# A change to a kernel

A Trainium2 kernel in raw Bass. Each change is traced through the code before it is run; then its result is given, and at the end why.

## The inputs

The reference program's inputs, by name, type and shape:

~~~text
x: float32 [1250, 1024]
src: int32 [40000]
dst: int32 [40000]
L0_gnn_W1: float32 [1024, 1500]
L0_gnn_b1: float32 [1500]
L0_gnn_W2: float32 [1500, 1024]
L0_gnn_b2: float32 [1024]
L0_ffn_W: float32 [1024, 1024]
L0_ffn_Wp: float32 [256, 1024]
L0_ffn_bp: float32 [256]
L0_ffn_sim: float32 [256, 4]
L0_ffn_temp: float32 [1]
L0_ffn_Wd0: float32 [1, 1024]
L0_ffn_Wu0: float32 [1024, 1]
L0_ffn_Wd1: float32 [2, 1024]
L0_ffn_Wu1: float32 [1024, 2]
L0_ffn_Wd2: float32 [4, 1024]
L0_ffn_Wu2: float32 [1024, 4]
L0_ffn_Wd3: float32 [8, 1024]
L0_ffn_Wu3: float32 [1024, 8]
~~~

## The kernel

This version passes the check below. Parts that the changes do not touch are left out, as marked.

~~~python
from contextlib import ExitStack
from math import ceil, floor, sqrt
import numpy as np
import concourse.bass as bass
from concourse import mybir
ALU = mybir.AluOpType
ACT = mybir.ActivationFunctionType
F32 = mybir.dt.float32
F16 = mybir.dt.float16
I32 = mybir.dt.int32
AX_X = mybir.AxisListType.X
P = 128
N = 1250
D = 1024
MID = 1500
E = 40000
PROJ = 256
RANKS = (1, 2, 4, 8)
NEXP = len(RANKS)
R = sum(RANKS)
PD = PROJ + R
CLAMP_MAX = float(np.log(1.0 / 0.01))
NT = -(-N // P)
FT = D // P
MT = -(-MID // P)
W = 16
NWIN = NT * P // W
SUP = 2 * W
NSUP = NT * P // SUP
SPT = P // SUP
KEYS = NT * W
NCH = -(-E // P)
CG = -(-NCH // P)
CROWS = CG * P
DSPLIT = [(0, 417), (417, 417), (834, 416)]
MIDP = MT * P
HALF = MIDP // 2
GP = 96
X_SCALE = 1024.0
ONE_PAIR = float(np.ones(2, np.float16).view(np.float32)[0])
T1_SCALE = 8.0
KG = 7
KRING = 4 * KG
SRING = 7 * KG
SLOTS = MT + 1
NG = -(-NCH // KG)
SPAN = 13
SKEYS = SPAN * NT
OVER = (SPAN - 1) * NT
OWN = SUP * NT
WBANK, WBANKS = 4, 4
WSLOTS = [1] * NWIN
WFIRST = list(range(NWIN + 1))
NSLOT = NWIN
def rows(t, n):
    return min(P, n - t * P)
REACH, REACH_0 = 4.8 / sqrt(E), 0.1 * P / E
BELOW, ABOVE, ROUND = 1.5, 0.5, 0.25
def chunk_ends():
    low, high = [], []
    for c in range(NCH):
        u = min((c + 1) * P / E, 1.0)
        a = REACH * sqrt(max(u - u * u, 1e-6)) + REACH_0
        low.append(max(0, ceil(N * max(u - a, 0.0) ** 2 - BELOW - ROUND)))
        high.append(min(N - 1, floor(N * (u + a) ** 2 + ABOVE + ROUND)))
    return low, high
LOW, HIGH = chunk_ends()
assert all((1 + sum(LOW[c] <= d <= HIGH[c] for c in range(NCH))) * P + 1 <= 2048 for d in range(N))
FIRST_CHUNK = [max(c for c in range(NCH) if LOW[c] < SUP * (u + 1)) for u in range(NSUP)]
LAST_CHUNK = [min(c for c in range(NCH) if HIGH[c] >= SUP * u) for u in range(NSUP)]
MARKS = sorted({c for c in range(NCH) if c % KG == 0 or c in LAST_CHUNK}, reverse=True)
def marks_to(c):
    return sum(1 for e in MARKS if e >= c)
def step_of(c):
    return NG - 1 - c // KG
def ended(u):
    return step_of(LAST_CHUNK[u])
FSLOT = 16
FBUFS = 3
NF = -(-NCH // FSLOT)
AHEAD = 2
def by_step(pairs):
    out = {NG: []}
    for step, item in pairs:
        out.setdefault(min(step, NG), []).append(item)
    return out
def by_vector(u):
    return u % 3 == 0 if u >= NSUP // 2 else u % 2 == 0
def taken_before(u, vector):
    return sum(1 for v in range(u, NSUP) if by_vector(v) == vector)
TAKE_V_AT = by_step((ended(u) + KRING // KG, u) for u in range(NSUP - 1, -1, -1) if by_vector(u))
TAKE_A_AT = by_step((ended(u) + 1, u) for u in range(NSUP - 1, -1, -1) if not by_vector(u))
JOIN_AT = by_step((ended(u) + 2, u) for u in range(NSUP - 2, -1, -1))
TAIL = 1
STATS_AT = by_step((3 + 2 * i, NT - 1 - i) for i in range(NT))
POOL_LO = 4
BATCHES = ((6, 10), (3, 6), (1, 3))
DEG_AT = by_step((ended(SPT * g) + 5, g) for g in range(NT - 1, 0, -1))
FACTOR_AT = {ended(SPT * b[0]) + 5: b for b in BATCHES}
VAL_AT = by_step((ended(SPT * b0) + 6 + b1 - 1 - g, g) for b0, b1 in BATCHES for g in range(b1 - 1, b0 - 1, -1))
HI_AT = by_step((ended(SPT * b0) + 8 + b1 - 1 - g, g) for b0, b1 in BATCHES for g in range(b1 - 1, b0 - 1, -1))
LO_AT = by_step((ended(SPT * b0) + 9 + 2 * (b1 - 1 - g), g) for b0, b1 in BATCHES
                for g in range(b1 - 1, max(b0, POOL_LO) - 1, -1))
SQ_A = 4
SIM_LATER = 5
SQ1_AT = {0: range(SQ_A, SQ_A + 4), 1: range(SQ_A + 4, SQ_A + 8), 2: range(SQ_A + 8, 2 * FT)}
W1_AT = {f: range(*v) for f, v in {3: (0, 3), 4: (3, 8), 5: (8, 12), 6: (12, 16)}.items()}
W2_AT = {7: (0, 1, 2), 8: (3, 4, 5), 9: (6, 7, 8), 10: (9, 10), 11: (11,)}
def build(nc, x, src_rows, dst_rows, ranges, line, member, W1, b1, W2, b2, WT, WpdT, bp, simT, temp, WuT, out):
    with ExitStack() as ctx:
        def sb(name, shape, dt):
            return ctx.enter_context(nc.sbuf_tensor(name, shape, dt))
        def sem(name):
            return ctx.enter_context(nc.semaphore(name))
        adj = sb("adj", [P, NT, NT * P], F16)
        arena2 = sb("arena2", [P, 2 * NT * D + NT * NT * P], F16)
        arena3 = sb("arena3", [P, SLOTS * 2048], F16)
        arena4 = sb("arena4", [P, 2 * NT * D], F16)
        class Carve:
            def __init__(self, arena, size):
                self.arena, self.at, self.size = arena, 0, size
            def take(self, n, dt=F16):
                words = n * (2 if dt != F16 else 1)
                v = self.arena[:, self.at:self.at + words]
                self.at += words
                assert self.at <= self.size, (self.at, self.size)
                return v if dt == F16 else v.bitcast(dt)
        A2, A3, A4 = 2 * NT * D + NT * NT * P, SLOTS * 2048, 2 * NT * D
        adj_flat = adj[:, :, :].rearrange("p t d -> p (t d)")
        pr = adj_flat[:, 0:2 * NT * PROJ].bitcast(F32).rearrange("p (t n) -> p t n", t=NT)
        extra = [adj_flat[:, 2 * NT * PROJ + 2 * D * i:2 * NT * PROJ + 2 * D * (i + 1)].bitcast(F32) for i in range(3)]
        c = Carve(arena2, A2)
        xs_hi = c.take(NT * D).rearrange("p (t f) -> p t f", t=NT)
        xs_lo = c.take(NT * D).rearrange("p (t f) -> p t f", t=NT)
        adj_rest = c.take(NT * NT * P).rearrange("p (t d) -> p t d", t=NT)
        c = Carve(arena2, A2)
        c.take(2 * NT * D)
        feat_words = c.take(FBUFS * FSLOT * P)
# ... lines 139 to 151 left out
        yT_lo = c.take(FT * NT * P).rearrange("p (k d) -> p k d", k=FT)
        wpd_lo = c.take(FT * PD + 8)[:, 0:FT * PD].rearrange("p (k n) -> p k n", k=FT)
        at = c.at
        rest2 = c.take(NT * NT * P).rearrange("p (t d) -> p t d", t=NT)
        c.at = at
        w_hi = c.take(FT * D).rearrange("p (k n) -> p k n", k=FT)
        c = Carve(arena4, A4)
        src_hot = c.take(SRING * P).rearrange("p (s n) -> p s n", s=SRING)
        at = c.at
        key_hot = c.take(KRING * SKEYS).rearrange("p (g s n) -> p g s n", s=KG, n=SKEYS)
        carry = c.take(NSUP * OVER).rearrange("p (u n) -> p u n", u=NSUP)
        feat = c.take(3 * CROWS).rearrange("p (j k e) -> p j k e", j=CG, k=3)
        keys = c.take(2 * CROWS).rearrange("p (h j e) -> p h j e", h=2, j=CG)
        slot_key = c.take(NG * KG * 2).rearrange("p (s two) -> p s two", two=2)
        key_iota = c.take(KEYS)
        place_row = c.take(NG * KG, I32)
        key_col = c.take(CROWS, F32)
        src_col = c.take(CROWS, F32)
        c = Carve(arena4, A4)
        c.take(at)
        dst_i, src_i, max_i, diff_i, up_i, low_i, sq_i = (c.take(CROWS, I32).rearrange("p (j e) -> p j e", j=CG)
                                                          for _ in range(7))
        key_slow = arena4[:, at:at + KEYS]
        c = Carve(arena4, A4)
        t1T = [c.take(FT * N).rearrange("p (k d) -> p k d", k=FT) for _ in range(2)]
        c = Carve(arena4, A4)
        z = [c.take(NT * D).rearrange("p (t f) -> p t f", t=NT) for _ in range(2)]
        c = Carve(arena4, A4)
        w_lo = c.take(FT * D).rearrange("p (k n) -> p k n", k=FT)
        g_rows = c.take(NT * GP).rearrange("p (t r) -> p t r", t=NT)
        gT = c.take(NT * P).rearrange("p (t d) -> p t d", t=NT)
# ... lines 183 to 188 left out
        stage = sb("stage", [P, 2, D], F32)
        junk = sb("junk", [P, D], mybir.dt.bfloat16)
        val = sb("val", [P, 2, 512], F32)
        row_bc = sb("row_bc", [P, 1280], F32)
        sim_bc = row_bc[:, 0:D].rearrange("p (e n) -> p e n", e=NEXP)
        bp_bc = row_bc[:, D:D + PROJ]
        ident = sb("ident", [P, P], F32)
        big16 = sb("big16", [P, 2 * P + 2], F16)
        ident16 = big16[:, P:2 * P]
        next_row, corner = big16[:, P + 1:2 * P + 1], big16[:, 1:P + 1]
        minus16 = sb("minus16", [P, P], F16)
        ones = sb("ones", [P, P], F32)
        ones16 = sb("ones16", [P, 2], F16)
        line16 = sb("line16", [P, P], F16)
        win_key = sb("win_key", [P, NWIN], F32)
        flag_i = sb("flag_i", [1, 2], I32)
        ends16 = sb("ends16", [P, 2 * CG], F16)
        place16 = sb("place16", [P, CG + 1], F16)
        ends_i = sb("ends_i", [P, 4 * CG], I32)
        cols = sb("cols", [P, 256], F32)
        used_cols = [0]
        def col(n):
            used_cols[0] += n
            assert used_cols[0] <= 256
            return cols[:, used_cols[0] - n:used_cols[0]]
# ... lines 214 to 224 left out
        b1c, b1s = col(MT), col(MT)
        small = sb("small", [P, 320], F32)
        used_small = [0]
        def sm(n):
            used_small[0] += n
            assert used_small[0] <= 320
            return small[:, used_small[0] - n:used_small[0]]
        w1_ss, w2_ss, w_ss, wpd_ss = sm(2 * FT), sm(MT), sm(FT), sm(FT)
        t1_ss, h_ss = sm(3 * FT), sm(3 * MT)
# ... lines 234 to 239 left out
        Z_, G_ = B1_, T1_
        C_H, C_P, C_B, C_L = range(4)
        gate = sb("gate", [P, 13, NT, NEXP], F32)
# ... lines 243 to 246 left out
        psum = ctx.enter_context(nc.psum_tensor("psum", [P, 8 * 512], F32))
        bank = [psum[:, i * 512:(i + 1) * 512] for i in range(8)]
        score = [psum[:, i * 512:(i + 2) * 512] for i in (0, 2)]
        rest_dram = nc.dram_tensor("adj_rest_dram", (P, NT * NT * P), F16, kind="Internal").ap()
        S = {}
        class Sems:
            def __getitem__(self, name):
                if name not in S:
                    S[name] = sem(name)
                return S[name]
        S_ = Sems()
# ... lines 258 to 263 left out
            def __init__(self, eng, s):
                self.eng, self.s, self.n = eng, S_[s], 0
            def __call__(self, ins):
                self.n += 1
                ins.then_inc(self.s, 1)
                self.eng.wait_ge(self.s, self.n)
# ... lines 270 to 284 left out
        at_buffer, before = [], []
# ... lines 286 to 292 left out
        def loaded(eng, i):
            b, number = at_buffer[i]
            eng.wait_ge(stage_in[b], 16 * number)
            return buffers[b]
        def stage_freed(eng, i):
            if loads[i][0] == "sq":
                eng.wait_ge(S_["stage_sq"], squares[i + 1])
            else:
                eng.wait_ge(S_["stage_lo"], i + 1 - squares[i + 1])
        def places(a, k, c0):
            if a == "W1":
                v = arena3[:, :].rearrange("p (s h k n) -> p s h k n", s=SLOTS, h=2, k=FT)
                q = slice(1 + c0 // P, 1 + (c0 + HALF) // P)
                return v[:, q, 0, k, :], v[:, q, 1, k, :], W1_
            if a == "W2":
                return w2_slot[k][:, 0, :], w2_slot[k][:, 1, :], W2_
            if a == "Wpd":
                return wpd_hi[:, k, :], wpd_lo[:, k, :], PD_
            return w_hi[:, k, :], w_lo[:, k, :], WW_
        def invert_root(eng, link, square, out, tmp, power=None, root=None):
            if root is None:
                link(eng.tensor_tensor(out, square, power, ALU.pow))
            else:
                link(eng.reciprocal(out, root))
            link(eng.tensor_tensor(tmp, out, out, ALU.mult))
            link(eng.tensor_tensor(tmp, tmp, square, ALU.mult))
            link(eng.tensor_scalar(tmp, tmp, -0.5, 1.5, ALU.mult, ALU.add))
            link(eng.tensor_tensor(out, out, tmp, ALU.mult))
        def scales(eng, link, c):
            link(eng.tensor_tensor(xscale[:, c], isd[:, c], rstd[:, c], ALU.mult))
            link(eng.tensor_scalar(xscale[:, c], xscale[:, c], X_SCALE, None, ALU.mult))
            return eng.tensor_tensor(xbias[:, c], xscale[:, c], nmean[:, c], ALU.mult)
        def wbank(u):
            return bank[WBANK + u % WBANKS]
        def own_part(b):
            return b[:, OVER:OVER + OWN].rearrange("p (d t) -> p t d", t=NT)
        def adj_window(u):
            return adj[:, :, bass.ds(u * SUP, SUP)]
        def rest_window(u):
            return adj_rest[:, :, bass.ds(u * SUP, SUP)]
        def slow_window(b):
            return b[:, 0:OWN].rearrange("p (d t) -> p t d", t=NT)
        NCONST = 7
        block = ctx.enter_context(nc.Block())
        @block.sync
        def _(sp):
            sp.dma_start(dst_i[:], dst_rows.rearrange("(j p) e -> p j e", p=P)).then_inc(S_["dst_in"], 16)
            sp.dma_start(src_i[:], src_rows.rearrange("(j p) e -> p j e", p=P)).then_inc(S_["src_in"], 16)
            sp.dma_start(line16[:], line).then_inc(S_["line_in"], 16)
            def load_x(t):
                m = rows(t, N)
                sp.dma_start(x_raw[0:m, t, :], x[t * P:t * P + m, :]).then_inc(x_in[t], 16)
            def load_features(q):
                r = (NF - 1 - q) * FSLOT
                for k in (2, 0, 1):
                    sp.dma_start(feat_rows[k:k + 1, q % FBUFS, :], feat[r % P:r % P + FSLOT, r // P, k, :])\
                        .then_inc(feat_in[q % FBUFS], 16)
            def load(i):
                kind, a, k, c0, n = loads[i]
                b = at_buffer[i][0]
                if before[i] is not None:
                    stage_freed(sp, before[i])
                elif b >= 2:
                    sp.wait_ge(S_["o_mm"], NT)
                m = rows(k, nrows[a])
                sp.dma_start(buffers[b][0:m, 0:n], dram[a][k * P:k * P + m, c0:c0 + n])\
                    .then_inc(stage_in[b], 16)
            load_x(NT - 1)
            load_x(NT - 2)
            sp.wait_ge(S_["feat_ones"], 1)
            sp.wait_ge(S_["feat_made_a"], 2)
            sp.wait_ge(S_["feat_made_v"], 1)
            for q in range(FBUFS):
                load_features(q)
            for t in range(NT - 3, -1, -1):
                load_x(t)
            for i in range(2):
                load(i)
            sp.wait_ge(S_["flag_set"], 1)
            bad = sp.value_load(flag_i[0:1, 0:1], min_val=0, max_val=P)
            with sp.If(bad == 0):
                for q in range(FBUFS, NF):
                    sp.wait_ge(S_["score_made"], step_of(FSLOT * (NF - 1 - (q - FBUFS))) + 1)
                    load_features(q)
            with sp.Else():
                sp.wait_ge(S_["flag_set"], 1)
            second_x = [i for i, l in enumerate(loads) if l[:2] == ("split", "Wpd")][2]
            for i in range(2, len(loads)):
                if i == second_x:
                    sp.wait_ge(S_["z_mm"], NT)
                    for t in range(NT):
                        m = rows(t, N)
                        sp.dma_start(x2[0:m, t, :], x[t * P:t * P + m, :]).then_inc(xr_in[t], 16)
                load(i)
        @block.gpsimd
        def _(gp):
# ... lines 389 to 395 left out
            for o, v in ((ones16[:], 1.0), (ones[:], 1.0), (place16[:], 0.0)):
                gp.memset(o, v).then_inc(S_["consts"], 1)
            gp.wait_ge(S_["cleared"], 1)
            rlink = Link(gp, "link_r")
            rlink(gp.iota(number, [[P, CG]], base=1, channel_multiplier=1, allow_small_or_imprecise_dtypes=True))
# ... lines 401 to 403 left out
            rlink(gp.tensor_scalar(reach, reach, 1e-6, None, ALU.max))
            gp.wait_ge(S_["cleared"], 5)
            rlink(gp.tensor_tensor(low_end, reach, minus_half[:, 0, 0:CG], ALU.pow))
            rlink(gp.tensor_tensor(reach, reach, low_end, ALU.mult))
# ... lines 408 to 419 left out
            for o, pattern in ((win_key[:], [[KEYS, NWIN]]),):
                gp.iota(o, pattern, base=0, channel_multiplier=0,
                        allow_small_or_imprecise_dtypes=True).then_inc(S_["consts"], 1)
            gp.wait_ge(S_["cleared"], 7)
            gp.dma_start(b1c, b1).then_inc(S_["b1_in"], 16)
            def source_lo(g):
                m = rows(g, N)
                gp.wait_ge(S_["xhi_made"], NT - g)
                gp.tensor_tensor(xs_lo[0:m, g, :], x_raw[0:m, g, :], xs_hi[0:m, g, :], ALU.subtract)\
                    .then_inc(S_["xlo_made"], 1)
            def x_val(g):
                m = rows(g, N)
                gp.tensor_scalar(x_raw[0:m, g, :], x_raw[0:m, g, :], xscale[0:m, g:g + 1], xbias[0:m, g:g + 1],
                                 ALU.mult, ALU.add).then_inc(S_["xval_made"], 1)
            def factors(glink, g0, g1):
                n, c = g1 - g0, slice(g0, g1)
                gp.wait_ge(S_["bn_made"], NT - (g0 if g0 >= 3 else 0))
                gp.wait_ge(S_["degree_out"], NT - g0)
                glink(gp.tensor_scalar(degv[:, c], degv[:, c], 1.0, None, ALU.max))
                invert_root(gp, glink, xsq[:, :, c], xinv[:, :, c], ntmp[:, :, 0:n], minus_half[:, :, 0:n])
                glink(scales(gp, glink, c))
                if g0 == TAIL:
                    t = slice(0, TAIL)
                    invert_root(gp, glink, xsq[:, 0, t], xinv[:, 0, t], ntmp[:, 0, t], minus_half[:, 0, t])
            def join(u):
                gp.wait_ge(S_["adj_v"], taken_before(u, True))
                gp.wait_ge(S_["adj_a"], taken_before(u, False))
                a = adj[:, :, u * SUP + SUP - SPAN + 1:u * SUP + SUP]
                gp.tensor_tensor(a, a, carry[:, u + 1, :].rearrange("p (d t) -> p t d", t=NT), ALU.add)\
                    .then_inc(S_["joined"], 1)
# ... lines 450 to 506 left out
            for j in range(2):
                c = slice(j * 512, (j + 1) * 512)
                gp.wait_ge(S_["res_made"], NT + j)
                gp.dma_start(out[t * P:t * P + m, c], res[t % 2][0:m, c]).then_inc(out_done[t % 2], 16)
            gp.wait_ge(out_done[(t + 1) % 2], 16 * (NT // 2))
            gp.wait_ge(out_done[t % 2], 16 * (NT // 2 + 1))
        @block.vector
        def _(dve):
            V = nc.vector
            link = Link(dve, "link_v")
            V.memset(cols[:], 0.0).then_inc(S_["cleared"], 1)
            dve.wait_ge(S_["cleared"], 1)
            V.memset(pair_one, ONE_PAIR).then_inc(S_["cleared"], 1)
            for o, v in ((eps_c, 1e-5), (minus_half, -0.5), (xsq, 1.0)):
                V.memset(o, v).then_inc(S_["cleared"], 1)
            for o in (small[:], gate[:]):
                V.memset(o, 0.0).then_inc(S_["cleared"], 1)
            dve.wait_ge(S_["dst_in"], 16)
            link(V.scalar_tensor_tensor(max_i, dst_i, float(NWIN * W), dst_i, ALU.is_lt, ALU.mult))
            V.tensor_reduce(cmax, max_i, AX_X, ALU.max)
            link(V.tensor_reduce(cmin, dst_i, AX_X, ALU.min))
            V.tensor_copy(ends16[:], ends).then_inc(S_["ends_made"], 1)
            dve.wait_ge(S_["src_in"], 16)
            V.tensor_scalar(low_i, src_i, P - 1, None, ALU.bitwise_and).then_inc(S_["sources_cut"], 1)
            dve.wait_ge(S_["sources_cut"], 1)
            V.tensor_tensor(sq_i, low_i, low_i, ALU.mult).then_inc(S_["sources_cut"], 1)
            V.tensor_scalar(over13, cmax, float(SPAN - 1), None, ALU.subtract)
            V.tensor_copy(ends_i[:, 0:CG], cmax)
            V.tensor_scalar(up_i, src_i, P.bit_length() - 1, None, ALU.logical_shift_right)
            dve.wait_ge(S_["sources_cut"], 2)
            dve.wait_ge(S_["feat_made_a"], 1)
# ... lines 538 to 560 left out
            def x_val(g):
                m = rows(g, N)
                V.tensor_scalar(x_raw[0:m, g, :], x_raw[0:m, g, :], xscale[0:m, g:g + 1], xbias[0:m, g:g + 1],
                                ALU.mult, ALU.add).then_inc(S_["xval_made_v"], 1)
            def source_lo(g):
                m = rows(g, N)
                dve.wait_ge(S_["xhi_made"], NT - g)
                V.tensor_tensor(xs_lo[0:m, g, :], x_raw[0:m, g, :], xs_hi[0:m, g, :], ALU.subtract)\
                    .then_inc(S_["xlo_made_v"], 1)
            def x_stats(t, link):
                m = rows(t, N)
                dve.wait_ge(x_in[t], 16)
                for j in range(2):
                    ins = V.bn_stats(stats[0:m, 6 * j:6 * j + 6], x_raw[0:m, t, j * 512:(j + 1) * 512])
                link(ins)
                link(V.bn_aggr(mv[0:m, :], stats[0:m, :].rearrange("p (a b) -> p a b", a=2)))
                V.tensor_scalar(nmean[0:m, t:t + 1], mv[0:m, 0:1], -1.0, None, ALU.mult)
                V.tensor_scalar(xsq[0:m, 0, t:t + 1], mv[0:m, 1:2], 1e-5, None, ALU.add).then_inc(S_["bn_made"], 1)
            def isd_diagonals(q):
                j = 2 - q
                if q < 2:
                    dve.wait_ge(S_["xval_made"], NT - SPT * j)
                else:
                    dve.wait_ge(S_["bcast_made"], 1)
                for i in range(4 * j, min(4 * j + 4, NT)):
                    ins = V.tensor_scalar(val[:, q % 2, (i % 4) * P:(i % 4 + 1) * P], ident[:], isd[:, i:i + 1],
                                          None, ALU.mult)
                ins.then_inc(S_["diag_made"], 1)
            def short_path():
# ... lines 590 to 598 left out
                def take(u):
                    dve.wait_ge(S_["mains_done"], marks_to(LAST_CHUNK[u]))
                    ins = V.tensor_copy(adj_window(u), own_part(wbank(u)))
                    if u:
                        ins = V.tensor_copy(carry[:, u, :], wbank(u)[:, 0:OVER])
                    ins.then_inc(S_["adj_v"], 1)
                for st in range(NG):
# ... lines 606 to 608 left out
                    if st >= KRING // KG:
                        dve.wait_ge(S_["mains_done"], marks_to(KG * (NG - 1 - (st - KRING // KG))))
                    for u in TAKE_V_AT.get(st, ()):
                        take(u)
# ... lines 613 to 626 left out
            def long_path():
# ... lines 628 to 638 left out
                with dve.Fori(0, NWIN) as w:
                    with dve.Fori(0, NCH) as c:
                        dve.wait_ge(S_["slow_used"], w * NCH + c + 1)
                        V.tensor_scalar(src_hot[:, 0, :], key_iota[:, 0:P], src_col[:, bass.ds(c, 1)], None,
                                        ALU.is_equal)
# ... lines 644 to 688 left out
            def split_lo(i):
                kind, a, k, c0, n = loads[i]
                m = rows(k, nrows[a])
                dve.wait_ge(S_["stage_hi"], i + 1 - squares[i + 1])
                hi, lo, p = places(a, k, c0)
                src = buffers[at_buffer[i][0]][0:m, 0:n]
                if a == "W1":
                    src = src.rearrange("p (s n) -> p s n", n=P)
                V.scalar_tensor_tensor(lo[0:m], src, pw[0:m, p:p + 1], hi[0:m], ALU.mult, ALU.subtract)\
                    .then_inc(S_["stage_lo"], 1)
            def norms_ready(n):
                dve.wait_ge(S_["norm_done"], n)
            def t1_val(i):
                f, (n0, n) = i // 3, DSPLIT[i % 3]
                if i % 3 == 0:
                    dve.wait_ge(S_["t1_mm"], f + 1)
                if i == 0:
                    dve.wait_ge(S_["bcast_used"], 3)
                if i >= 2:
                    dve.wait_ge(S_["t1_lo"], i - 1)
                V.tensor_tensor(val[:, i % 2, 0:n], bank[3 * (f % 2) + i % 3][:, 0:n], row_bc[:, n0:n0 + n], ALU.mult)\
                    .then_inc(S_["t1_val"], 1)
            def t1_lo(i):
                f, (n0, n) = i // 3, DSPLIT[i % 3]
                dve.wait_ge(S_["t1_hi"], i + 1)
                V.tensor_tensor(t1T[1][:, f, n0:n0 + n], val[:, i % 2, 0:n], t1T[0][:, f, n0:n0 + n], ALU.subtract)\
                    .then_inc(S_["t1_lo"], 1)
# ... lines 716 to 801 left out
            def yT_lo_tile(t):
                m = rows(t, N)
                for j in range(2):
                    dve.wait_ge(S_["yt_hi"], 2 * t + j + 1)
                    V.tensor_tensor(yT_lo[:, 4 * j:4 * j + 4, t * P:t * P + m],
                                    bank[6 + j][:, :].rearrange("p (k d) -> p k d", k=4)[:, :, 0:m],
                                    yT_hi[:, 4 * j:4 * j + 4, t * P:t * P + m], ALU.subtract)\
                        .then_inc(S_["yt_lo"], 1)
# ... lines 810 to 826 left out
            def sim_products(t):
                m = rows(t, N)
                dve.wait_ge(S_["p_val"], t + 1)
                for e in range(NEXP):
                    if t:
                        dve.wait_ge(S_["dots_made"], NEXP * (t - 1) + e + 1)
                    V.tensor_tensor_reduce(out=scratch[0:m, e, :], in0=pr[0:m, t, :], in1=sim_bc[0:m, e, :],
                                           scale=1.0, scalar=0.0, op0=ALU.mult, op1=ALU.add,
                                           accum_out=dots[0:m, t, e:e + 1]).then_inc(S_["dots_made"], 1)
# ... lines 836 to 860 left out
            def each(v):
                return v.unsqueeze(2).to_broadcast([P, NT, NEXP])
# ... lines 863 to 923 left out
        def _(act):
            A = nc.scalar.activation
            link = Link(act, "link_a")
            last_note = [None]
            def note_free():
                if last_note[0]:
                    act.wait_ge(S_[last_note[0][0]], last_note[0][1])
            def noted(name, value):
                last_note[0] = (name, value)
            def square(i):
                kind, a, k, c0, n = loads[i]
                m = rows(k, nrows[a])
                ss = {"W1": w1_ss, "W2": w2_ss, "W": w_ss, "Wpd": wpd_ss}[a]
                q = 2 * k + c0 // HALF if a == "W1" else k
                src = loaded(act, i)
                note_free()
                A(junk[0:m, 0:n], src[0:m, 0:n], ACT.Square, accum_out=ss[0:m, q:q + 1])\
                    .then_inc(S_["stage_sq"], 1)
                noted("stage_sq", squares[i + 1])
            def add_up(q, v):
                note_free()
                last_note[0] = None
                return A(junk[:, 0:v.shape[1]], v, ACT.Copy, accum_out=sums[:, q:q + 1])
            def norm(n, q0, q1):
                act.wait_ge(S_["norm_sum"], n)
                A(norms[:, q0:q1], bank[7][:, 0:q1 - q0], ACT.Sqrt).then_inc(S_["norm_done"], 1)
            def split_hi(i):
                kind, a, k, c0, n = loads[i]
                m = rows(k, nrows[a])
                hi, lo, p = places(a, k, c0)
                src = loaded(act, i)[0:m, 0:n]
                if a == "W1":
                    src = src.rearrange("p (s n) -> p s n", n=P)
                A(hi[0:m], src, ACT.Copy, scale=pw[0:m, p:p + 1]).then_inc(S_["stage_hi"], 1)
            def degree_out(g, d):
                act.wait_ge(S_["deg_done"], NT - g)
                if g < TAIL:
                    A(last_root[:, g:g + 1], d, ACT.Sqrt)
                A(degv[:, g:g + 1], d, ACT.Copy).then_inc(S_["degree_out"], 1)
            def source_hi(g):
                m = rows(g, N)
                if g >= TAIL:
                    act.wait_ge(S_["xval_made"], NT - g)
                else:
                    act.wait_ge(S_["xval_made_v"], TAIL - g)
                A(xs_hi[0:m, g, :], x_raw[0:m, g, :], ACT.Copy).then_inc(S_["xhi_made"], 1)
            def take(u):
                act.wait_ge(S_["mains_done"], marks_to(LAST_CHUNK[u]))
                A(adj_window(u), own_part(wbank(u)), ACT.Copy)
                A(carry[:, u, :], wbank(u)[:, 0:OVER], ACT.Copy).then_inc(S_["adj_a"], 1)
            def take_rest(u, from_bank, number):
                act.wait_ge(S_["sub_done"], number)
                A(rest_window(u), slow_window(from_bank), ACT.Copy).then_inc(S_["rest_made"], 1)
            act.wait_ge(S_["cleared"], 5)
            A(warm, eps_c, ACT.Sqrt)
            words = feat_words.bitcast(F32)
            A(words, pair_one.to_broadcast([P, FBUFS * FSLOT * P // 2]), ACT.Copy).then_inc(S_["feat_ones"], 1)
            act.wait_ge(S_["sources_cut"], 1)
            A(feat[:, :, 0, :], low_i, ACT.Square).then_inc(S_["feat_made_a"], 1)
            A(feat[:, :, 2, :], low_i, ACT.Copy).then_inc(S_["feat_made_a"], 1)
            act.wait_ge(S_["places_turned"], 1)
            A(place_row[0:1, :], bank[5][0:1, 0:NG * KG], ACT.Copy, scale=2.0).then_inc(S_["places_made"], 1)
            act.wait_ge(S_["flag_set"], 1)
            bad = act.value_load(flag_i[0:1, 0:1], min_val=0, max_val=P)
            with act.If(bad == 0):
                def source_hots(st):
                    g = NG - 1 - st
                    n = min(KG, NCH - KG * g)
                    if st >= SRING // KG:
                        act.wait_ge(S_["mains_done"], marks_to(KG * (NG - 1 - (st - SRING // KG))))
                    act.wait_ge(S_["score_made"], st + 1)
                    q = KG * st % SRING
                    A(src_hot[:, q:q + n, :].rearrange("p s n -> p (s n)"), score[st % 2][:, 0:n * P], ACT.Relu)\
                        .then_inc(S_["src_made"], 1)
                    for t in DEG_AT.get(st, ()):
                        degree_out(t, score[st % 2][:, KG * P + t:KG * P + t + 1])
                act.wait_ge(S_["turned"], 1)
                act.wait_ge(S_["slot_keys_v"], 1)
                A(slot_key[:, 0:2 * P, :], bank[4][:, 0:2 * P].unsqueeze(2).to_broadcast([P, 2 * P, 2]), ACT.Copy)\
                    .then_inc(S_["slot_keys_a"], 1)
                for g in range(AHEAD):
                    source_hots(g)
                for st in range(NG):
                    for u in TAKE_A_AT.get(st, ()):
                        take(u)
                    if st + AHEAD < NG:
                        source_hots(st + AHEAD)
                    for g in HI_AT.get(st, ()):
                        source_hi(g)
                for u in TAKE_A_AT[NG]:
                    take(u)
                for g in HI_AT[NG]:
                    source_hi(g)
                for i in range(2):
# ... lines 1018 to 1023 left out
            with act.Else():
# ... lines 1025 to 1027 left out
                with act.Fori(0, NT) as g:
                    for j in range(SPT):
                        act.wait_ge(S_["win_done"], SPT * g + j + 1)
                        A(adj_window(SPT * g + j), slow_window(bank[j]), ACT.Copy).then_inc(S_["slow_taken"], 1)
                        take_rest(SPT * g + j, bank[j], SPT * g + j + 1)
                for i in range(2):
# ... lines 1034 to 1042 left out
            for q in range(3):
                j = 2 - q
                act.wait_ge(S_["bcast_made"], q + 1)
                n = min(512, NT * P - 512 * j)
                A(row_bc[:, 512 * j:512 * j + n], bank[7 - q % 2][:, 0:n], ACT.Copy, scale=T1_SCALE / X_SCALE)\
                    .then_inc(S_["bcast_used"], 1)
            n1 = [i for i, l in enumerate(loads) if l[0] == "split" and l[1] == "W1"]
            for f in range(FT):
                for j in range(3):
                    i, (n0, n) = 3 * f + j, DSPLIT[j]
                    act.wait_ge(S_["t1_val"], i + 1)
                    A(t1T[0][:, f, n0:n0 + n], val[:, i % 2, 0:n], ACT.Copy).then_inc(S_["t1_hi"], 1)
                    act.wait_ge(S_["t1_hi"], i + 1)
                    note_free()
# ... lines 1057 to 1079 left out
            for mt in range(MT):
# ... lines 1081 to 1085 left out
                for j in range(3):
# ... lines 1087 to 1089 left out
                    A(val[0:m, i % 2, 0:n], bank[3 * (mt % 2) + j][0:m, 0:n], ACT.Relu, bias=b1s[0:m, mt:mt + 1],
                      scale=coef[0:m, C_H:C_H + 1]).then_inc(S_["h_val"], 1)
                    act.wait_ge(S_["h_val"], i + 1)
                    A(hT[0][0:m, mt, n0:n0 + n], val[0:m, i % 2, 0:n], ACT.Copy).then_inc(S_["h_hi"], 1)
                    act.wait_ge(S_["h_hi"], i + 1)
                    note_free()
# ... lines 1096 to 1118 left out
            for t in range(NT):
# ... lines 1120 to 1123 left out
                for j in range(2):
# ... lines 1125 to 1129 left out
                    act.wait_ge(S_["z_val"], i + 1)
                    A(z[0][0:m, t, j * 512:(j + 1) * 512], val[0:m, i % 2, :], ACT.Copy).then_inc(S_["z_hi"], 1)
                if t < 4:
                    for k in (2 * t, 2 * t + 1):
# ... lines 1134 to 1143 left out
            def yT_hi_tile(t):
                m = rows(t, N)
                for j in range(2):
                    act.wait_ge(S_["yt_mm"], 2 * t + j + 1)
                    A(yT_hi[:, 4 * j:4 * j + 4, t * P:t * P + m],
                      bank[6 + j][:, :].rearrange("p (k d) -> p k d", k=4)[:, :, 0:m], ACT.Copy)\
                        .then_inc(S_["yt_hi"], 1)
            npd = [i for i, l in enumerate(loads) if l[0] == "split" and l[1] == "Wpd"]
            for t in range(NT):
# ... lines 1153 to 1156 left out
                if t == 0:
                    act.wait_ge(S_["z_lo"], 2 * NT)
                else:
                    act.wait_ge(S_["yt_mm"], 2 * t)
                A(val[0:m, :, :].rearrange("p a b -> p (a b)"), x2[0:m, t, :], ACT.Identity, bias=lnr[0:m, 3:4],
                  scale=lnr[0:m, 2:3]).then_inc(S_["y_made"], 1)
                if t >= 1:
                    yT_hi_tile(t - 1)
# ... lines 1165 to 1188 left out
                    act.wait_ge(S_["wu_in"], 48)
                    note_free()
                    A(junk[0:R, 0:D], wu_raw[0:R, :], ACT.Square, accum_out=sums[0:R, WU_:WU_ + 1])\
                        .then_inc(S_["norm_in"], 1)
                    noted("norm_in", 6)
            norm(6, WU_, WU_ + 1)
            act.wait_ge(S_["p_sq"], NT)
            A(pnorm, pss, ACT.Sqrt).then_inc(S_["p_norm"], 1)
            A(tempe, tempv, ACT.Exp).then_inc(S_["temp_exp"], 1)
            act.wait_ge(S_["exp_in"], 1)
            A(ex, logit, ACT.Exp).then_inc(S_["exp_out"], 1)
        @block.tensor
        def _(pe):
            T = nc.tensor
            pe.wait_ge(S_["consts"], NCONST - 1)
            pe.wait_ge(S_["cleared"], 7)
            pe.wait_ge(S_["ends_made"], 1)
            T.matmul(bank[6][:, 0:2 * CG], next_row, ends16[:], start=True, stop=False, skip_group_check=True)
            T.matmul(bank[6][:, 0:2 * CG].rearrange("p (k j) -> p k j", k=2)[:, :, 0:CG - 1], corner,
                     ends16[:].rearrange("p (k j) -> p k j", k=2)[:, :, 1:CG], start=False, stop=True,
                     skip_group_check=True).then_inc(S_["shifted"], 1)
            pe.wait_ge(S_["odd_made"], 1)
            T.matmul(bank[7][0:1, 0:1], badc[:, 0:1], ones[:, 0:1], start=True, stop=True).then_inc(S_["flag_sum"], 1)
            pe.wait_ge(S_["keys_ready"], 1)
            for j in range(CG):
                ins = T.matmul(bank[4][:, j * P:(j + 1) * P], keys[:, 0, j, :], ident16, start=True, stop=True)
            ins.then_inc(S_["turned"], 1)
            pe.wait_ge(S_["places_cut"], 1)
            for j in range(CG):
                ins = T.matmul(bank[5][0:1, j * P:(j + 1) * P], place16[:, j:j + 1], ident16, start=True, stop=True)
            ins.then_inc(S_["places_turned"], 1)
            def close_slow(b, i, t):
                T.matmul(slow_window(b)[:, bass.ds(t, 1), :], ident16, ident16[:, i * SUP:(i + 1) * SUP],
                         start=False, stop=True, skip_group_check=True).then_inc(S_["win_done"], 1)
            def subtract(u, b):
                T.matmul(slow_window(b), minus16[:], adj_window(u), start=False, stop=True,
                         skip_group_check=True).then_inc(S_["sub_done"], 1)
            def degrees(g, parts, d):
                for i, a in enumerate(parts):
                    for t in range(NT):
                        ins = T.matmul(d, a[:, t, g * P:(g + 1) * P], ones16[:, 0:1], start=(i == 0 and t == 0),
                                       stop=(i == len(parts) - 1 and t == NT - 1))
                ins.then_inc(S_["deg_done"], 1)
            def t1_part(f, t, js, first, last):
                m = rows(t, N)
                for p, xp in enumerate((xs_hi, xs_lo)):
                    for j in js:
                        n0, n = DSPLIT[j]
                        ins = T.matmul(bank[3 * (f % 2) + j][:, 0:n], xp[0:m, t, f * P:(f + 1) * P],
                                       adj[0:m, t, n0:n0 + n], start=(first and p == 0), stop=(last and p == 1),
                                       skip_group_check=True)
                return ins
            def sources_ready(t):
                if t >= POOL_LO:
                    pe.wait_ge(S_["xlo_made"], NT - t)
                else:
                    pe.wait_ge(S_["xlo_made_v"], POOL_LO - t)
            def broadcast(q):
                j = 2 - q
                pe.wait_ge(S_["diag_made"], q + 1)
                for i in range(4 * j, min(4 * j + 4, NT)):
                    k = (i % 4) * P
                    ins = T.matmul(bank[7 - q % 2][:, k:k + P], ones[:], val[:, q % 2, k:k + P], start=True, stop=True)
                ins.then_inc(S_["bcast_made"], 1)
            pe.wait_ge(S_["flag_set"], 1)
            bad = pe.value_load(flag_i[0:1, 0:1], min_val=0, max_val=P)
            with pe.If(bad == 0):
                place = [[pe.alloc_register(f"place{h}_{i}") for i in range(KG)] for h in range(2)]
                def scores(st):
                    g = NG - 1 - st
                    if st >= 2:
                        pe.wait_ge(S_["src_made"], st - 1)
                    for t in DEG_AT.get(st - 2, ()):
                        pe.wait_ge(S_["degree_out"], NT - t)
                    for t in DEG_AT.get(st, ()):
                        pe.wait_ge(S_["joined"], NSUP - 1 - SPT * t)
                        degrees(t, (adj,), score[st % 2][:, KG * P + t:KG * P + t + 1])
                    for c in range(min(KG * g + KG, NCH) - 1, KG * g - 1, -1):
                        k = c % KG * P
                        q, f = NF - 1 - c // FSLOT, c % FSLOT * P
                        if c in (NCH - 1, KG * g + KG - 1) or f == (FSLOT - 1) * P:
                            pe.wait_ge(feat_in[q % FBUFS], 48 * (q // FBUFS + 1))
                        ins = T.matmul(score[st % 2][:, k:k + P], feat_rows[:, q % FBUFS, f:f + P], line16[:],
                                       start=True, stop=True)
                    ins.then_inc(S_["score_made"], 1)
                def open_window(u):
                    if u + WBANKS < NSUP:
                        pe.wait_ge(S_["adj_v"], taken_before(u + WBANKS, True))
                        pe.wait_ge(S_["adj_a"], taken_before(u + WBANKS, False))
                    if u == NSUP - WBANKS:
                        pe.wait_ge(S_["slot_keys_v"], 1)
                        pe.wait_ge(S_["slot_keys_a"], 1)
                    for lo, hi in ((0, OVER), (OWN, OVER + OWN)) if u < NSUP - 2 else ((0, OVER + OWN),):
                        T.matmul(wbank(u)[:, lo:hi], ident16, zero16[:, lo:hi], start=(lo == 0), stop=False,
                                 skip_group_check=True)
                    T.matmul(own_part(wbank(u))[:, u // SPT, :], ident16,
                             ident16[:, u % SPT * SUP:(u % SPT + 1) * SUP], start=False, stop=False,
                             skip_group_check=True)
                pe.wait_ge(S_["line_in"], 16)
                for st in range(AHEAD):
                    scores(st)
                pe.wait_ge(S_["places_made"], 1)
                pe.load(place[0][0:NCH - KG * (NG - 1)], place_row[0:1, KG * (NG - 1):NCH])
                for st in range(NG):
                    g = NG - 1 - st
                    n = min(KG, NCH - KG * g)
                    if st + AHEAD < NG:
                        scores(st + AHEAD)
                    at = [pe.snap(r, min_val=512 * WBANK, max_val=512 * (WBANK + WBANKS - 1) + NT * (SUP - 1))
                          for r in place[st % 2][0:n]]
                    if g:
                        pe.load(place[(st + 1) % 2], place_row[0:1, KG * (g - 1):KG * g])
                    pe.wait_ge(S_["src_made"], st + 1)
                    pe.wait_ge(S_["key_made"], st + 1)
                    for i in range(n - 1, -1, -1):
                        c = KG * g + i
                        for u in range(NSUP - 1, -1, -1):
                            if FIRST_CHUNK[u] == c:
                                open_window(u)
                        ins = T.matmul(psum[:, bass.ds(at[i], SKEYS)], src_hot[:, KG * st % SRING + i, :],
                                       key_hot[:, st % (KRING // KG), i, :], start=False, stop=False,
                                       skip_group_check=True)
                        if c in MARKS:
                            ins.then_inc(S_["mains_done"], 1)
                pe.wait_ge(S_["joined"], NSUP - 1 - DSPLIT[1][0] // SUP)
                for t in (9, 8):
                    sources_ready(t)
# ... lines 1316 to 1323 left out
            with pe.Else():
                pe.wait_ge(S_["feat_made_a"], 2)
                pe.wait_ge(S_["slow_keys"], 1)
                pe.wait_ge(S_["places_made"], 1)
                for i, parts in enumerate(((keys[:, 0], keys[:, 1]), (feat[:, :, 2],))):
                    for j in range(CG):
# ... lines 1330 to 1334 left out
                def slow_windows(g):
                    for j in range(SPT):
# ... lines 1337 to 1339 left out
                        for h in range(2):
                            with pe.Fori(0, NCH) as c:
                                pe.wait_ge(S_["slow_made"], (2 * u + h) * NCH + c + 1)
                                T.matmul(bank[j][:, h * KEYS:(h + 1) * KEYS], src_hot[:, 0, :], key_slow,
                                         start=False, stop=True, skip_group_check=True).then_inc(S_["slow_used"], 1)
# ... lines 1345 to 1359 left out
            def norm_mm(n, q0, q1):
                pe.wait_ge(S_["norm_in"], n)
                if n == 1:
                    pe.wait_ge(S_["bcast_used"], 3)
                else:
                    pe.wait_ge(S_["norm_done"], n - 1)
                T.matmul(bank[7][:, 0:q1 - q0], ones[:], sums[:, q0:q1], start=True, stop=True)\
                    .then_inc(S_["norm_sum"], 1)
            def t1_rest(f):
                with pe.If(big > 0):
                    for t in range(NT):
                        m = rows(t, N)
                        for xp in (xs_hi, xs_lo):
                            for j, (n0, n) in enumerate(DSPLIT):
                                T.matmul(bank[3 * (f % 2) + j][:, 0:n], xp[0:m, t, f * P:(f + 1) * P],
                                         adj_rest[0:m, t, n0:n0 + n], start=False, stop=False, skip_group_check=True)
# ... lines 1376 to 1430 left out
            for t in range(NT):
# ... lines 1432 to 1436 left out
                for k in range(MT):
                    K = rows(k, MID)
# ... lines 1439 to 1464 left out
            def conv2(t, s, a, first, last):
                m, K = rows(t, N), rows(s, N)
                for p in range(2):
                    for j in range(2):
                        ins = T.matmul(bank[2 * ((t + 1) % 3) + j][0:m, :], a[0:K, s, t * P:t * P + m],
                                       z[p][0:K, s, j * 512:(j + 1) * 512], start=(first and p == 0),
                                       stop=(last and p == 1), skip_group_check=True)
                return ins
# ... lines 1473 to 1489 left out
            def project(t):
                m = rows(t, N)
                b = bank[(t + 4) % 6]
                pe.wait_ge(S_["x2_done"], min(NT, 8 + t // 2))
                if t >= 6:
                    pe.wait_ge(S_["p_used"], t - 5)
                pe.wait_ge(S_["yt_lo"], 2 * t + 2)
                for k in range(FT):
                    for q, (yp, wp) in enumerate(((yT_hi, wpd_hi), (yT_hi, wpd_lo), (yT_lo, wpd_hi))):
                        ins = T.matmul(b[0:m, 0:PD], yp[:, k, t * P:t * P + m], wp[:, k, :],
                                       start=(k == 0 and q == 0), stop=(k == FT - 1 and q == 2))
                ins.then_inc(S_["p_mm"], 1)
# ... lines 1502 to 1528 left out
            def low_rank(t):
                m = rows(t, N)
                q0 = 4 * ((t + 1) % 2)
                if t >= 4:
                    pe.wait_ge(S_["res_half"], 2 * (t - 1))
                elif t >= 2:
                    pe.wait_ge(S_["res_made"], t - 1)
                for j in range(2):
                    ins = T.matmul(bank[q0 + 2 + j][0:m, :], gT[0:GP, t, 0:m], wu[0:GP, j * 512:(j + 1) * 512],
                                   start=True, stop=True)
                ins.then_inc(S_["l_mm"], 1)
# ... lines 1540 to 1555 left out
def square_line():
    l = np.arange(P)
    out = np.zeros((P, P), np.float16)
    out[0], out[1], out[2], out[3], out[4] = -1, -1, 2 * l, -(l * l // 16 * 16), 1 - l * l % 16
    return out
def slot_members():
    out = np.zeros((NWIN + 1, NSLOT + 1), np.float16)
    out[:NWIN, NSLOT] = -KEYS * np.arange(NWIN)
    for w in range(NWIN):
        out[w, WFIRST[w]:WFIRST[w + 1]] = 1
        out[NWIN, WFIRST[w]:WFIRST[w + 1]] = np.arange(WSLOTS[w])
    return out
def kernel(**inputs):
# ... lines 1569 to 1591 left out
    args = [nc.dram_tensor("in_" + k, v.shape, mybir.dt.from_np(v.dtype), kind="ExternalInput").ap()
            for k, v in arrays.items()]
    o = nc.dram_tensor("out", (N, D), F32, kind="ExternalOutput").ap()
# ... lines 1595 to 1598 left out
~~~

## The check

Each version is built for the chip and then run in the instruction-level simulator with its race detector on. The run must end, and the outputs must be finite and agree with the reference within bounds. A version can fail by a data race, a semaphore race, a deadlock, NaN or inf, wrong values, a read of memory that it has not written, or a refusal by the build. The simulator fills memory that was never written with NaN and refuses most reads of bytes that still belong to an earlier tile.

## Change 1, to the kernel above

~~~diff
--- before.py
+++ after.py
@@ -8,6 +8,7 @@
 F32 = mybir.dt.float32
 F16 = mybir.dt.float16
 I32 = mybir.dt.int32
+I16 = mybir.dt.int16
 AX_X = mybir.AxisListType.X
 P = 128
 N = 1250
@@ -40,6 +41,7 @@
 ONE_PAIR = float(np.ones(2, np.float16).view(np.float32)[0])
 T1_SCALE = 8.0
 KG = 7
+KROW = 8
 KRING = 4 * KG
 SRING = 7 * KG
 SLOTS = MT + 1
@@ -120,7 +122,7 @@
             def __init__(self, arena, size):
                 self.arena, self.at, self.size = arena, 0, size
             def take(self, n, dt=F16):
-                words = n * (2 if dt != F16 else 1)
+                words = n * (1 if dt in (F16, I16) else 2)
                 v = self.arena[:, self.at:self.at + words]
                 self.at += words
                 assert self.at <= self.size, (self.at, self.size)
@@ -164,7 +166,8 @@
         keys = c.take(2 * CROWS).rearrange("p (h j e) -> p h j e", h=2, j=CG)
         slot_key = c.take(NG * KG * 2).rearrange("p (s two) -> p s two", two=2)
         key_iota = c.take(KEYS)
-        place_row = c.take(NG * KG, I32)
+        c.at = -(-c.at // 8) * 8
+        place_row = c.take(NG * KROW, I16).rearrange("p (g i) -> p g i", i=KROW)
         key_col = c.take(CROWS, F32)
         src_col = c.take(CROWS, F32)
         c = Carve(arena4, A4)
@@ -519,7 +522,7 @@
             V.memset(pair_one, ONE_PAIR).then_inc(S_["cleared"], 1)
             for o, v in ((eps_c, 1e-5), (minus_half, -0.5), (xsq, 1.0)):
                 V.memset(o, v).then_inc(S_["cleared"], 1)
-            for o in (small[:], gate[:]):
+            for o in (small[:], gate[:], place_row[0:1, :, KG:KROW]):
                 V.memset(o, 0.0).then_inc(S_["cleared"], 1)
             dve.wait_ge(S_["dst_in"], 16)
             link(V.scalar_tensor_tensor(max_i, dst_i, float(NWIN * W), dst_i, ALU.is_lt, ALU.mult))
@@ -982,7 +985,8 @@
             A(feat[:, :, 0, :], low_i, ACT.Square).then_inc(S_["feat_made_a"], 1)
             A(feat[:, :, 2, :], low_i, ACT.Copy).then_inc(S_["feat_made_a"], 1)
             act.wait_ge(S_["places_turned"], 1)
-            A(place_row[0:1, :], bank[5][0:1, 0:NG * KG], ACT.Copy, scale=2.0).then_inc(S_["places_made"], 1)
+            A(place_row[0:1, :, 0:KG], bank[5][0:1, 0:NG * KG].rearrange("p (g i) -> p g i", i=KG), ACT.Copy, scale=2.0)\
+                .then_inc(S_["places_made"], 1)
             act.wait_ge(S_["flag_set"], 1)
             bad = act.value_load(flag_i[0:1, 0:1], min_val=0, max_val=P)
             with act.If(bad == 0):
@@ -1201,7 +1205,7 @@
         def _(pe):
             T = nc.tensor
             pe.wait_ge(S_["consts"], NCONST - 1)
-            pe.wait_ge(S_["cleared"], 7)
+            pe.wait_ge(S_["cleared"], 8)
             pe.wait_ge(S_["ends_made"], 1)
             T.matmul(bank[6][:, 0:2 * CG], next_row, ends16[:], start=True, stop=False, skip_group_check=True)
             T.matmul(bank[6][:, 0:2 * CG].rearrange("p (k j) -> p k j", k=2)[:, :, 0:CG - 1], corner,
@@ -1253,7 +1257,7 @@
             pe.wait_ge(S_["flag_set"], 1)
             bad = pe.value_load(flag_i[0:1, 0:1], min_val=0, max_val=P)
             with pe.If(bad == 0):
-                place = [[pe.alloc_register(f"place{h}_{i}") for i in range(KG)] for h in range(2)]
+                place = [[pe.alloc_register(f"place{h}_{i}") for i in range(KROW)] for h in range(2)]
                 def scores(st):
                     g = NG - 1 - st
                     if st >= 2:
@@ -1288,7 +1292,7 @@
                 for st in range(AHEAD):
                     scores(st)
                 pe.wait_ge(S_["places_made"], 1)
-                pe.load(place[0][0:NCH - KG * (NG - 1)], place_row[0:1, KG * (NG - 1):NCH])
+                pe.load(place[0], place_row[0:1, NG - 1, :])
                 for st in range(NG):
                     g = NG - 1 - st
                     n = min(KG, NCH - KG * g)
@@ -1297,7 +1301,7 @@
                     at = [pe.snap(r, min_val=512 * WBANK, max_val=512 * (WBANK + WBANKS - 1) + NT * (SUP - 1))
                           for r in place[st % 2][0:n]]
                     if g:
-                        pe.load(place[(st + 1) % 2], place_row[0:1, KG * (g - 1):KG * g])
+                        pe.load(place[(st + 1) % 2], place_row[0:1, g - 1, :])
                     pe.wait_ge(S_["src_made"], st + 1)
                     pe.wait_ge(S_["key_made"], st + 1)
                     for i in range(n - 1, -1, -1):
~~~

### Trace

1. The hunks in order.
- `I16` is a new dtype name.
- `KROW = 8` is a new constant.
- `Carve.take` counts 1 word for F16 and I16, and 2 words otherwise.
- `place_row` becomes I16 of shape [P, NG, 8] in arena4, started at a multiple of 8 words. `key_col` and `src_col` shift with it.
- Vector gains one memset of `place_row[0:1, :, 7:8]`, with a further increment of `cleared`.
- The ScalarE copy from bank 5 writes `place_row[0:1, :, 0:7]`.
- The PE wait on `cleared` goes from 7 to 8.
- The PE place registers go from 2×7 to 2×8.
- The two `pe.load` sites take 8 int16 elements of one row.

2. Layout, with NCH = 313, NG = 45, CG = 3, CROWS = 384. The words in arena4 are:
- `src_hot` 49·128 = 6272
- `key_hot` 28·130 = 3640, to 9912
- `carry` 40·120 = 4800, to 14712
- `feat` 1152, to 15864
- `keys` 768, to 16632
- `slot_key` 630, to 17262
- `key_iota` 160, to 17422

The rounding gives 17424. `place_row` takes 45·8 = 360, to 17784. `key_col` takes 768, to 18552, and `src_col` 768, to 19320. The arena holds 20480, and the old end was 19588. The byte start of `place_row` is 34848 = 16·2178. `key_col` starts at byte 35568, a multiple of 4. The Trainium skill's SBUF page asks for a start at a multiple of the element size, and both starts meet it.

3. Does `take` still size every other dtype correctly? The calls printed for arena4 use F16, I32, F32 and now I16. I32 and F32 still give 2 words each. I16 gives 1, and `return v if dt == F16 else v.bitcast(dt)` recasts between dtypes of equal width, so 360 columns stay 360 and split as (g i) with i = 8.

4. Does the early memset hit bytes that another early view uses? The second carve of arena4 starts at 6272 and holds seven I32 arrays of 768 words, ending at 11648. `key_slow` is 6272 to 6432. Neither reaches 17424. The clear is therefore harmless to `dst_i`, which a DMA may be filling at that moment.

5. Semaphore `cleared`. Vector increments it for `cols` (1), `pair_one` (2), the three constants (5), `small` and `gate` (7) and the pad (8). GpSimd waits for 1, 5 and 7, ScalarE for 5, and PE for 8. All printed increments come from Vector, whose queue is strict FIFO, and the new one is last, so the values 1 to 7 keep their meaning. The waits at 7 do not need the pad, because GpSimd is not shown touching `place_row`. The wait at 8 can be met, since the eighth memset precedes `dve.wait_ge(S_["dst_in"], 16)` and depends on nothing.

6. Is the pad ordered before its reader? PE passes `pe.wait_ge(S_["cleared"], 8)` at its top, and each `pe.load` follows on the same sequencer. The increment rides on the memset itself. The pad write has landed.

7. Could ScalarE's 2-byte writes between the pads race with the memset? The elements are disjoint. Even if a checker merged the strided range, ScalarE first waits `places_turned`, which PE increments only after its wait for `cleared` 8. The memset precedes the copy in any case.

8. The copy. Input `bank[5][0:1, 0:315]` is viewed as 45×7 and output is 45 rows of 7 with a step of 8, so both are [1,45,7]. Element g,i takes column 7g+i, the old flat index. For g = 0 these are columns 0..6, for g = 22 columns 154..160, for g = 44 columns 308..314. The PE loop writes 3·128 = 384 columns, all with `start=True`, so columns 313 and 314 were written. The PSUM side is an fp32 read and the narrow write goes to SBUF, so the PSUM page's narrow-write hazard does not apply.

9. Range. The snap bounds are 512·4 = 2048 and 512·7 + 10·31 = 3894, both under 32767. A positive int16 reads the same with either extension, and even integers in this range are exact in fp32 after `scale=2.0`. Columns 313 and 314 come from `place16`, whose computation is in left-out lines. They land only in registers 5 and 6 of the first load, and n = min(7, 313−308) = 5 keeps these out of `at`.

10. The loads. At the start, `place[0]` gets row 44, eight elements. For st = 0, g = 44, `at` snaps registers 0..4, then `place[1]` gets row 43. For st = 22, g = 22, `place[0]` is snapped for 7 registers and `place[1]` gets row 21. For st = 43, g = 1, `place[1]` is snapped and `place[0]` gets row 0. At st = 44, g = 0, no load follows. Row g holds chunks 7g..7g+6, and `at[i]` serves c = 7g+i, as before. Register 7 is never snapped, as `place[st % 2][0:n]` stops at 7.

11. Are the loaded bytes all written? Elements 0..6 of each row are written by ScalarE, guarded by `pe.wait_ge(S_["places_made"], 1)`. Element 7 is the zeroed pad. All 16 bytes of each row are defined. Without the pad, the eighth element would be NaN fill.

12. Is a register load of int16 legal, and eight at a time? Previously five or seven int32 elements were loaded. The Trainium skill does not say which dtypes or counts a register load takes. The 16-byte rows fit such a load, but a refusal cannot be excluded from the printed lines. The same holds for two more PE registers: 16 now stand beside up to 7 snapped values and those for `bad` and `big`, with no limit given.

13. Later reuse of the moved bytes. `t1T[1]` covers words 10000 to 20000. `place_row` lies in its slices f = 5 and 6, and `src_col` ends at 19320, inside f = 7. Vector writes these after `t1_hi`, which follows `t1_val` and `t1_mm`. PE signals `t1_mm` after its main loop, where the last load sits before the matmuls of st = 43. The hot-column reads of `key_col` and `src_col` are in `long_path` and precede `slow_made` and the matmuls that wait for it. The old positions were also inside `t1T[1]`, and the same chain covers the new ones. Some writers of these columns are in left-out lines, under the same names.

14. The long path. The Else branch waits on `places_made` and its printed lines load no place registers. ScalarE's write happens before the branch on either path. Out-of-range places on bad input could differ when narrowed to int16, but only the short path reads them. Lines of `short_path`, `long_path` and the part that fills `place16` are left out, and no use of `place_row` is printed there.

15. Weighing. Order, layout, index mapping, value range and initialisation all close. The riskiest new access is the eight-element int16 `pe.load(place[(st + 1) % 2], place_row[0:1, g - 1, :])`. Its bytes are closed by the pad memset with the `cleared` wait at 8 and by `places_made`. What stays open is whether the builder accepts that width, and next the register count. The forecast is a pass, with a build refusal as the main alternative.

Verdict before the run: it passes the check (chance of passing: 76 in 100).

### Result

The version passed the check. It also gave the right result on a Trainium2 chip.

## Why change 1 passed

A near version read memory that it had not written, or went out of bounds:

~~~text
RuntimeError: Attempt to read data for sbuf tensor arena4 (id: 9) accessed memory that's partially uninitialized
~~~

From that version to this one:

~~~diff
--- before.py
+++ after.py
@@ -523,5 +523,5 @@
             for o, v in ((eps_c, 1e-5), (minus_half, -0.5), (xsq, 1.0)):
                 V.memset(o, v).then_inc(S_["cleared"], 1)
-            for o in (small[:], gate[:]):
+            for o in (small[:], gate[:], place_row[0:1, :, KG:KROW]):
                 V.memset(o, 0.0).then_inc(S_["cleared"], 1)
             dve.wait_ge(S_["dst_in"], 16)
@@ -1206,5 +1206,5 @@
             T = nc.tensor
             pe.wait_ge(S_["consts"], NCONST - 1)
-            pe.wait_ge(S_["cleared"], 7)
+            pe.wait_ge(S_["cleared"], 8)
             pe.wait_ge(S_["ends_made"], 1)
             T.matmul(bank[6][:, 0:2 * CG], next_row, ends16[:], start=True, stop=False, skip_group_check=True)
~~~

The easiest place to break is the eighth element of each row. `pe.load(place[0], place_row[0:1, NG - 1, :])` now fills eight registers from eight int16 values, while ScalarE writes only `place_row[0:1, :, 0:KG]`, seven of them. Element 7 is written by nobody else in the printed lines before the load. The memset of `place_row[0:1, :, KG:KROW]` supplies it, with the eighth increment of `cleared`. `pe.wait_ge(S_["cleared"], 8)` at the top of the PE stream orders it before every load, and `places_made` orders the other seven.

The near version lacks that memset and waits for 7. Its message names `arena4` as "partially uninitialized". It does not name the instruction. The likely reader is the first load, of row 44, with 14 of its 16 bytes written. Register 7 is never snapped, since `place[st % 2][0:n]` has n of at most 7, yet the read itself is refused. That rule comes from the check's statement and the message.

The rest keeps its meaning. Row g, element i holds the old flat index 7g+i, and the snap bounds of 2048 to 3894 fit int16. In row 44, elements 5 and 6 come from columns 313 and 314 of bank 5, which lie within the 384 columns that the matmuls write.

The trace in hindsight. The forecast was right. Step 11 decided it: ScalarE covers elements 0 to 6, the memset covers element 7, and without the pad the load would meet unwritten bytes, which the near run bears out. Step 6 adds the order through `cleared` at 8. Recounted: 17424 for the start of `place_row`, 19320 for the new end against 19588 before, 45 rows of 7, eight increments of `cleared`, and a top place of 3894. The result settles the open doubts of step 12: the build takes the eight-element int16 load and the 16 place registers. Steps 9 and 13 rested partly on left-out lines, the filling of `place16` and some column writers. Step 14's statement that only the short path reads the places also rested on left-out lines.

To carry over. When rows are padded so that one register load takes a fixed count, check that the pad elements too are written, and that the reader waits for that write, even if the registers they fill are never used.
